# A change to a kernel

A Trainium2 kernel in raw Bass. Each change is traced through the code before it is run; then its result is given, and at the end why.

## The inputs

From the reference program:

~~~python
kernel_name = 'mk_vit_tower_cls_d1_tok_img768_r4_59e121'
~~~

The reference program's inputs, by name, type and shape:

~~~text
x: float32 [4, 3, 512, 192]
cls_tok: float32 [1, 1, 192]
L0_tok_freq_bands: float32 [6]
L0_tok_W: float32 [192, 6912]
L0_attn_norm1_w: float32 [192]
L0_attn_norm2_w: float32 [192]
L0_attn_wq: float32 [192, 512]
L0_attn_wk: float32 [192, 512]
L0_attn_wv: float32 [192, 192]
L0_attn_wo: float32 [192, 192]
L0_attn_bo: float32 [192]
L0_attn_u_param: float32 [8, 64]
L0_attn_v_param: float32 [8, 64]
L0_attn_w_pos: float32 [8, 64, 32]
L0_attn_w1: float32 [192, 384]
L0_attn_b1: float32 [384]
L0_attn_w2: float32 [384, 192]
L0_attn_b2: float32 [192]
L0_ffn_W1_w: float32 [192, 576]
L0_ffn_W1_b: float32 [576]
L0_ffn_W2_w: float32 [192, 192]
L0_ffn_W2_b: float32 [192]
L0_ffn_r_w: float32 [192, 8]
L0_ffn_r_b: float32 [8]
L0_ffn_fc_w: float32 [8, 192, 768]
L0_ffn_fc_b: float32 [8, 768]
L0_ffn_proj_w: float32 [8, 768, 192]
L0_ffn_proj_b: float32 [8, 192]
L0_ffn_ln1_w: float32 [192]
L0_ffn_ln1_b: float32 [192]
L0_ffn_ln2_w: float32 [192]
L0_ffn_ln2_b: float32 [192]
~~~

## The kernel

This version passes the check below. Parts that the changes do not touch are left out, as marked.

~~~python
from contextlib import ExitStack
import numpy as np
import concourse.bass as bass
from concourse import mybir
ALU = mybir.AluOpType
ACT = mybir.ActivationFunctionType
AX = mybir.AxisListType
F32 = mybir.dt.float32
F32R = mybir.dt.float32r
BF16 = mybir.dt.bfloat16
U32 = mybir.dt.uint32
B = 4
N = 512
L = N + 1
D = 192
DC = D // 2
BANDS = 6
XK = 3 * D
PADL = L + 1
HALF = PADL // 2
WINS = 2 * B
TOK = B * PADL
TILE = 103
TILES = [(t * TILE, min(TILE, L - t * TILE)) for t in range(5)]
NT = len(TILES)
H1, DK1, DV1, NPOS = 8, 64, 24, 32
REACH = 256
BASW = 2 * REACH + 2
H2, DH2 = 12, 16
G4 = 4
VW = 32
FF1 = 2 * D
EXPERTS, TOPK, HID = 8, 2, 4 * D
HC = HID // 128
MAGIC = 12582912.0
NO_SIGN = 0x7FFFFFFF
TWO_PI = 6.283185307179586
EPS = 1e-5
BIG = 1e30
UNITS = [(c, f) for c in range(4) for f in range(BANDS)] + [(4, j) for j in range(BANDS // 2)]
NU = len(UNITS)
class Shared:
    pass
def stand_alone(eng, passed):
    eng.sem_inc(passed, 1)
def embed_phase(nc, s):
    NF = 3
    QW = [0, 4, 12, 28, 2 * NU]
# ... lines 49 to 55 left out
    with ExitStack() as ctx:
        sb = lambda n, sh, dt=F32: ctx.enter_context(nc.sbuf_tensor(n, sh, dt))
# ... lines 58 to 90 left out
        @block.gpsimd
        def _(pool):
            pool.memset(zero[:, :], 0.0).then_inc(zero_set, 1)
        @block.vector
        def _(dve):
# ... lines 96 to 128 left out
        def _(act):
            act.wait_ge(set_done, 1)
            with act.Fori(0, B) as b:
                for u in range(NU):
                    act.wait_ge(turn_done, b * NU + u + 1)
                    act.wait_ge(feat_free, b * NU + u + 1)
                    act.activation(feat[:, u % NF, 0, :], turn[:, u % NF, :], ACT.Sin,
                                   scale=TWO_PI).then_inc(sin_done, 1)
                    act.wait_ge(aturn_done, b * NU + u + 1)
                    act.activation(feat[:, u % NF, 1, :], aturn[:, u % NF, :], ACT.Sin,
                                   bias=half_pi[:, :], scale=-TWO_PI).then_inc(cos_done, 1)
# ... lines 140 to 167 left out
def win(t, w):
    return t[0:DC, :, w // 2, (w % 2) * HALF:(w % 2) * HALF + HALF]
def both(ap):
    return ap.unsqueeze(1).broadcast_to([DC, 2, HALF])
def layernorm_phase(nc, s, tag, src, dst):
# ... lines 173 to 176 left out
    with ExitStack() as ctx:
        sb = lambda n, sh, dt=F32: ctx.enter_context(nc.sbuf_tensor(f"{tag}_{n}", sh, dt))
# ... lines 179 to 202 left out
        def _(dve):
            dve.memset(mean_w[:, :], 1.0 / D).then_inc(set_done, 1)
            dve.memset(eps[:, :], EPS).then_inc(set_done, 1)
            for w in range(WINS):
                dve.wait_ge(mean_done, w + 1)
                dve.tensor_tensor(win(dst, w), win(src, w), both(mean[w % 2]), ALU.subtract).then_inc(centered, 1)
            for w in range(WINS):
                dve.wait_ge(root_done, w + 1)
                dve.reciprocal(root[:, w, :], root[:, w, :]).then_inc(inverted, 1)
                dve.wait_ge(inverted, w + 1)
                dve.tensor_tensor(win(dst, w), win(dst, w), both(root[:, w, :]), ALU.mult).then_inc(scaled, 1)
        @block.scalar
        def _(act):
            for w in range(WINS):
                act.wait_ge(centered, w + 1)
                act.activation(win(sq, w), win(dst, w), ACT.Square).then_inc(squared, 1)
            act.wait_ge(set_done, 2)
            for w in range(WINS):
                act.wait_ge(var_done, w + 1)
                act.activation(root[:, w, :], var[w % 2], ACT.Sqrt, bias=eps[:, :]).then_inc(root_done, 1)
def rmsnorm_phase(nc, s, tag, src, weight_cols, dst, spill=None):
# ... lines 224 to 227 left out
    with ExitStack() as ctx:
        sb = lambda n, sh, dt=F32: ctx.enter_context(nc.sbuf_tensor(f"{tag}_{n}", sh, dt))
# ... lines 230 to 237 left out
        def _(sp):
            sp.dma_start(weight[:, :], weight_cols).then_inc(weight_in, 16)
            if spill:
                sp.dma_start(spill[0], spill[1]).then_inc(spilled, 16)
                sp.wait_ge(spilled, 16)
        @block.gpsimd
        def _(pool):
            pool.memset(dst[DC:DC + 1, :, :, :], 1.0).then_inc(set_done, 1)
        @block.tensor
        def _(pe):
            pe.wait_ge(set_done, 3)
            for w in range(WINS):
                pe.wait_ge(squared, w + 1)
                if w >= 2:
                    pe.wait_ge(root_done, w - 1)
                for c in range(2):
                    mm = pe.matmul(ms[w % 2], mean_w[:, :], win(sq, w)[:, c, :], start=c == 0, stop=c == 1)
                mm.then_inc(ms_done, 1)
        @block.vector
        def _(dve):
            dve.memset(mean_w[:, :], 1.0 / D).then_inc(set_done, 1)
            dve.memset(eps[:, :], EPS).then_inc(set_done, 1)
            dve.wait_ge(weight_in, 16)
            for w in range(WINS):
                dve.wait_ge(root_done, w + 1)
                dve.reciprocal(root[:, w, :], root[:, w, :]).then_inc(inverted, 1)
                dve.wait_ge(inverted, w + 1)
                for c in range(2):
                    dve.scalar_tensor_tensor(out=win(dst, w)[:, c, :], in0=win(src, w)[:, c, :],
                                             scalar=weight[:, c:c + 1], in1=root[:, w, :],
                                             op0=ALU.mult, op1=ALU.mult).then_inc(scaled, 1)
        @block.scalar
        def _(act):
            for w in range(WINS):
                act.activation(win(sq, w), win(src, w), ACT.Square).then_inc(squared, 1)
            act.wait_ge(set_done, 3)
            for w in range(WINS):
                act.wait_ge(ms_done, w + 1)
                act.activation(root[:, w, :], ms[w % 2], ACT.Sqrt, bias=eps[:, :]).then_inc(root_done, 1)
def attention_phase(nc, s):
    NG = H1 * NT
    AHEAD = 10
    LAG = 4
    LATE = 3
    RT, MR, TT = 4, 5, LATE + 1
    SLOTS = G4 + 1
    SUMMING = range(G4 * NT + LATE, G4 * NT + LATE + NT)
    score_pair = lambda g: 0 if SUMMING[0] - 1 <= g <= SUMMING[-1] + 1 else g % 2
    last_in_pair = [max([e for e in range(g) if score_pair(e) == score_pair(g)], default=None) for g in range(NG)]
    slot = lambda h: h if h < SLOTS else h - SLOTS
    by_vector = lambda g: g % 4 == 3
    vector_parts = lambda n: n // 4
    scalar_parts = lambda n: n - n // 4
    RING = s.RING
    sem = lambda n: s.sem(f"a_{n}")
    (const_in, merged, merged_out, image_in, made, hi_done, prod_free, copied_k, part1, rest1, part2, part3, stacked) = (
        sem("const_in"), sem("merged"), sem("merged_out"), sem("image_in"), sem("made"), sem("hi_done"),
        sem("prod_free"), sem("copied_k"), sem("part1"), sem("rest1"), sem("part2"), sem("part3"),
        [sem(f"stacked{i}") for i in range(2)])
    (pos_done, pos_out_a, pos_out_d, scores_done, biased, exp_done, flipped, put_a, put_d) = (
        sem("pos_done"), sem("pos_out_a"), sem("pos_out_d"), sem("scores_done"), sem("biased"), sem("exp_done"),
        sem("flipped"), sem("put_a"), sem("put_d"))
    passed = sem("passed")
    stored, bias_in = [sem(f"stored{i}") for i in range(RING)], [sem(f"bias_in{i}") for i in range(MR)]
    (total_inv, weighed, values_done, values_out, wo_done, image_done, pad_set) = (
        sem("total_inv"), sem("weighed"), sem("values_done"), sem("values_out"), sem("wo_done"), sem("image_done"),
        sem("pad_set"))
    PRODS = [("p", 0), ("v", (0, 1)), ("v", (2, 3)), ("v", (4,)), ("q", 0), ("k", 0), ("p", 1)] + [
        (k, p) for p in range(1, H1 // 2) for k in "qk"]
    PROD_PAIR = (3, 1, 0)
    after_product = lambda n: range(max(0, (n - 5) * 2), min(AHEAD, (n - 4) * 2)) if n >= 5 else range(0)
    NP = len(PRODS)
    NHI = 2 + H1 * 2
    with ExitStack() as ctx:
        sb = lambda n, sh, dt=F32: ctx.enter_context(nc.sbuf_tensor(f"a_{n}", sh, dt))
        wq, wk = sb("wq", [DC + 1, 2, H1 * DK1]), sb("wk", [DC + 1, 2, H1 * DK1])
        wv = sb("wv", [DC + 1, 2, H1 * VW])
        wqT = sb("wqT", [DK1, H1, 2, DC + 1])
        wpos = sb("wpos", [DK1, H1, NPOS])
        wqpos = sb("wqpos", [DC + 1, 2, H1 * NPOS])
        wo = sb("wo", [128, 2, D])
        bo = sb("bo", [DC, 2])
        table = sb("table", [3 * NPOS, PADL], BF16)
        h1 = sb("h1", [DC + 1, 2, PADL])
        v = sb("v", [TILE, NT, H1 * VW])
        q = sb("q", [128, H1, PADL], F32R)
        kh, kl = sb("kh", [128, H1, PADL + 2], F32R), sb("kl", [128, H1, PADL + 2], F32R)
        parts = sb("parts", [128, 3, PADL], BF16)
        rest = sb("rest", [128, PADL])
        qpos = sb("qpos", [3 * NPOS, H1, PADL], BF16)
        pos = sb("pos", [TILE, RT, PADL])
        bias = sb("bias", [TILE, MR, PADL])
        scores = sb("scores", [TILE, TT, PADL + 1])
        least, total, inv = sb("least", [TILE, TT]), sb("total", [TILE, TT]), sb("inv", [TILE, TT])
        probsT = sb("probsT", [TILE, SLOTS, NT, PADL])
        on = sb("on", [128, 2, PADL])
        pairs = [(s.bank[2 * i], s.bank[2 * i + 1]) for i in range(4)]
        psum2 = lambda i, rows=128: s.psum[0:rows, 2 * i:2 * i + 2, 0:HALF]
        halves = lambda ap: ap.rearrange("p (w n) -> p w n", w=2)
        block = ctx.enter_context(nc.Block(no_gpsimd_drain=True))
        @block.sync
        def _(sp):
            for dst, src in ((wqT, s.d["a_wqT"]), (wpos, s.d["a_wpos"]), (wv, s.d["a_wv"]), (wq, s.d["a_wq"]), (wk, s.d["a_wk"]),
                             (wo, s.d["a_wo"]), (bo, s.d["a_bo"]), (rest[0:3 * NPOS], s.d["a_table"])):
                sp.dma_start(dst[:], src).then_inc(const_in, 16)
            with sp.Fori(0, B) as b:
                def stack(hg):
                    sp.wait_ge(part3, b * 2 + hg + 1)
                    for j in range(G4):
                        for part in range(3):
                            sp.dma_start(qpos[NPOS * part:NPOS * part + NPOS, hg * G4 + j, :],
                                         parts[NPOS * j:NPOS * j + NPOS, part, :]).then_inc(stacked[hg], 16)
                stack(0)
                for g in range(NG + LAG):
                    if g == 2:
                        stack(1)
                    if g < NG:
                        i0, r = TILES[g % NT]
                        x = g % RING
                        uses = NG // RING
                        if g >= RING:
                            sp.wait_ge(bias_in[(g - RING) % MR], 16 * (b * (NG // MR) + (g - RING) // MR + 1))
                            stand_alone(sp, passed)
                        if by_vector(g):
                            sp.wait_ge(pos_out_d, b * vector_parts(NG) + vector_parts(g + 1))
                        else:
                            sp.wait_ge(pos_out_a, b * scalar_parts(NG) + scalar_parts(g + 1))
                        sp.dma_start(s.shear[x, 0:r, L - 1 - REACH:L - 1 - REACH + PADL],
                                     pos[0:r, g % RT, :]).then_inc(stored[x], 16)
                    if g >= LAG:
                        h = g - LAG
                        i0, r = TILES[h % NT]
                        x = h % RING
                        sp.wait_ge(stored[x], 16 * (b * (NG // RING) + h // RING + 1))
                        stand_alone(sp, passed)
                        if h >= MR:
                            sp.wait_ge(biased, b * NG + (h - MR) + 1)
                        row = s.shear.rearrange("x r c -> x (r c)")[x, L - 1 - i0:L - 1 - i0 + r * (s.PITCH - 1)]
                        sp.dma_start(bias[0:r, h % MR, 0:L],
                                     row.rearrange("(r c) -> r c", r=r)[:, 0:L]).then_inc(bias_in[h % MR], 16)
                sp.wait_ge(biased, (b + 1) * NG)
                stand_alone(sp, passed)
        @block.gpsimd
        def _(pool):
            pool.memset(bias[:, :, L:PADL], -BIG).then_inc(pad_set, 1)
            pool.memset(scores[:, :, PADL:PADL + 1], 0.0).then_inc(pad_set, 1)
            pool.memset(probsT[:, :, :, L:PADL], 1.0).then_inc(pad_set, 1)
            pool.memset(kh[:, :, PADL:PADL + 2].bitcast(F32), 0.0).then_inc(pad_set, 1)
            pool.memset(kl[:, :, PADL:PADL + 2].bitcast(F32), 0.0).then_inc(pad_set, 1)
            with pool.Fori(0, B) as b:
                lo = 0
                for kind, p in PRODS:
                    if kind == "p":
                        pool.wait_ge(rest1, b * 2 + p + 1)
                        if p:
                            pool.wait_ge(stacked[p - 1], 16 * 3 * G4 * (b + 1))
                        stand_alone(pool, passed)
                        pool.tensor_copy(parts[:, 1, :], rest[:, :]).then_inc(part2, 1)
                        pool.wait_ge(part2, b * 2 + p + 1)
                        pool.tensor_tensor(parts[:, 2, :], rest[:, :], parts[:, 1, :], ALU.subtract).then_inc(part3, 1)
                for g in range(NG):
                    pool.wait_ge(total_inv, b * NG + g + 1)
                    stand_alone(pool, passed)
                    row = scores[0:TILES[g % NT][1], g % TT, 0:PADL]
                    pool.tensor_scalar(row, row, inv[0:TILES[g % NT][1], g % TT:g % TT + 1], 1.0, ALU.mult,
                                       ALU.mult).then_inc(weighed, 1)
                pool.wait_ge(stacked[1], 16 * 3 * G4 * (b + 1))
        @block.tensor
        def _(pe):
            pe.wait_ge(const_in, 16 * 8)
            for c in range(2):
                for h in range(H1):
                    mm = pe.matmul(pairs[0][c][0:DC + 1, NPOS * h:NPOS * h + NPOS], wqT[:, h, c, :], wpos[:, h, :],
                                   start=True, stop=True)
            mm.then_inc(merged, 1)
            pe.wait_ge(merged_out, 2)
            pe.sem_inc(image_done, 2)
            with pe.Fori(0, B) as b:
                def product(n):
                    kind, p = PRODS[n]
                    if kind == "v":
                        pe.wait_ge(image_in, b + 1)
                    if n >= 3:
                        pe.wait_ge(prod_free, b * NP + n - 2)
                    elif PROD_PAIR[n] == 0:
                        pe.wait_ge(image_done, b * 2 + 2)
                    for w in range(2):
                        out = pairs[PROD_PAIR[n % 3]][w]
                        for c in range(2):
                            rows = DC + c
                            if kind == "v":
                                if w < len(p):
                                    i0, r = TILES[p[w]]
                                    mm = pe.matmul(out[0:r, 0:H1 * VW], h1[0:rows, c, i0:i0 + r], wv[0:rows, c, :],
                                                   start=c == 0, stop=c == 1)
                            else:
                                wt = {"p": wqpos, "q": wq, "k": wk}[kind]
                                x = s.h1T[0:rows, c, bass.ds(b, 1), w * HALF:w * HALF + HALF].rearrange("p b n -> p (b n)")
                                mm = pe.matmul(out[:, 0:HALF], wt[0:rows, c, 128 * p:128 * p + 128], x,
                                               start=c == 0, stop=c == 1)
                    mm.then_inc(made, 1)
                def wait_position_out(n):
                    if n % NG and not by_vector(n - 1):
                        pe.wait_ge(pos_out_a, b * scalar_parts(NG) + scalar_parts(n))
                    elif n % NG:
                        pe.wait_ge(pos_out_d, b * vector_parts(NG) + vector_parts(n))
                    else:
                        pe.wait_ge(pos_out_a, b * scalar_parts(NG) + scalar_parts(n))
                        pe.wait_ge(pos_out_d, b * vector_parts(NG) + vector_parts(n))
                def position(g):
                    h, t = divmod(g, NT)
                    i0, r = TILES[t]
                    if g == 0:
                        pe.wait_ge(image_done, b * 2 + 2)
                    else:
                        wait_position_out(g)
                    if h % G4 == 0 and t == 0:
                        pe.wait_ge(stacked[h // G4], 16 * 3 * G4 * (b + 1))
                    for w in range(2):
                        mm = pe.matmul(pairs[2][w][0:r, 0:HALF], qpos[:, h, i0:i0 + r],
                                       table[:, w * HALF:w * HALF + HALF], start=True, stop=True)
                    mm.then_inc(pos_done, 1)
                def score(g):
                    h, t = divmod(g, NT)
                    i0, r = TILES[t]
                    if g == 0:
                        pe.wait_ge(prod_free, (b + 1) * NP)
                    if t == 0:
                        pe.wait_ge(copied_k, b * 2 * H1 + 2 * h + 2)
                    if last_in_pair[g] is not None:
                        pe.wait_ge(biased, b * NG + last_in_pair[g] + 1)
                    if g == SUMMING[-1] + 2:
                        pe.wait_ge(values_out, b * 4 + 2)
                    for w in range(2):
                        for k in (kh, kl):
                            mm = pe.matmul(pairs[score_pair(g)][w][0:r, 0:HALF + 1], q[:, h, i0:i0 + r],
                                           k[:, h, w * HALF:w * HALF + HALF + 1], start=k is kh, stop=k is kl)
                    mm.then_inc(scores_done, 1)
                def flip(g):
                    i0, r = TILES[g % NT]
                    pe.wait_ge(weighed, b * NG + g + 1)
                    if g >= 1:
                        pe.wait_ge(put_a, b * NG + g)
                        pe.wait_ge(put_d, b * NG + g)
                    for jb in range(NT):
                        mm = pe.transpose(pairs[3][jb // 3][0:TILE, TILE * (jb % 3):TILE * (jb % 3) + r],
                                          scores[0:r, g % TT, TILE * jb:TILE * jb + TILE], s.ident[0:r, 0:r])
                    mm.then_inc(flipped, 1)
                def values(hg, w, jb, tiles, score_tile):
                    if jb == 0:
                        pe.wait_ge(put_a, b * NG + tiles)
                        pe.wait_ge(put_d, b * NG + tiles)
                        pe.wait_ge(biased, b * NG + score_tile + 1)
                    rows = TILES[jb][1]
                    for k in range(G4):
                        h = hg * G4 + k
                        mm = pe.matmul(pairs[1][w][VW * k:VW * k + VW, 0:HALF], v[0:rows, jb, VW * h:VW * h + VW],
                                       probsT[0:rows, slot(h), jb, w * HALF:w * HALF + HALF],
                                       start=jb == 0, stop=jb == NT - 1, skip_group_check=True)
                    if jb == NT - 1:
                        mm.then_inc(values_done, 1)
                def project(w):
                    pe.wait_ge(values_out, b * 4 + 2 + w + 1)
                    for c in range(2):
                        for hg in range(2):
                            mm = pe.matmul(pairs[2 * c][w][0:DC, 0:HALF], wo[:, hg, DC * c:DC * c + DC],
                                           on[:, hg, w * HALF:w * HALF + HALF], start=hg == 0, stop=hg == 1)
                        if w:
                            mm.then_inc(wo_done, 1)
                for n in range(NP):
                    product(n)
                    for g in after_product(n):
                        position(g)
                for g in range(NG):
                    score(g)
                    if g + AHEAD < NG:
                        position(g + AHEAD)
                    if g in SUMMING:
                        for n in range(2 * (g - SUMMING[0]), 2 * (g - SUMMING[0]) + 2):
                            values(0, n // NT, n % NT, G4 * NT, SUMMING[0] - 2)
                    if g >= LATE:
                        flip(g - LATE)
                flip(NG - 3)
                flip(NG - 2)
                for jb in range(NT):
                    values(1, 0, jb, NG - 2, NG - 1)
                flip(NG - 1)
                wait_position_out(NG)
                project(0)
                for jb in range(NT):
                    values(1, 1, jb, NG, NG - 1)
                project(1)
            pe.wait_ge(image_done, 2 * (B + 1))
        @block.scalar
        def _(act):
            with act.Fori(0, B) as b:
                act.wait_ge(pad_set, 5)
                def position_out(g):
                    act.wait_ge(pos_done, b * NG + g + 1)
                    if g >= RT:
                        x = (g - RT) % RING
                        act.wait_ge(stored[x], 16 * (b * (NG // RING) + (g - RT) // RING + 1))
                    act.copy(halves(pos[:, g % RT, :])[0:TILES[g % NT][1]], psum2(2, TILES[g % NT][1])).then_inc(pos_out_a, 1)
                def put(g):
                    i0, r = TILES[g % NT]
                    act.wait_ge(flipped, b * NG + g + 1)
                    if g == SLOTS * NT:
                        act.wait_ge(values_done, b * 4 + 2)
                    src = s.psum[0:TILE, 6, 0:3 * TILE].rearrange("p (j n) -> p j n", j=3)[:, :, 0:r]
                    act.copy(probsT[:, slot(g // NT), 0:3, i0:i0 + r], src).then_inc(put_a, 1)
                def weigh(g):
                    i0, r = TILES[g % NT]
                    act.wait_ge(biased, b * NG + g + 1)
                    act.activation(scores[0:r, g % TT, 0:PADL], scores[0:r, g % TT, 0:PADL], ACT.Exp,
                                   bias=least[0:r, g % TT:g % TT + 1], scale=-1.0,
                                   accum_out=total[0:r, g % TT:g % TT + 1]).then_inc(exp_done, 1)
                def values_copy(hg, w):
                    act.wait_ge(values_done, b * 4 + hg * 2 + w + 1)
                    act.copy(on[:, hg, w * HALF:w * HALF + HALF], pairs[1][w][:, 0:HALF]).then_inc(values_out, 1)
                for n, (kind, p) in enumerate(PRODS):
                    if kind == "p":
                        act.wait_ge(made, b * NP + n + 1)
                        if p:
                            act.wait_ge(stacked[p - 1], 16 * 3 * G4 * (b + 1))
                        act.copy(halves(parts[:, 0, :]), psum2(PROD_PAIR[n % 3])).then_inc(hi_done, 1)
                    elif kind in "qk":
                        act.wait_ge(made, b * NP + n + 1)
                        for e in range(2):
                            dst = (q if kind == "q" else kh)[0:DK1, 2 * p + e, 0:PADL]
                            act.copy(halves(dst), psum2(PROD_PAIR[n % 3])[DK1 * e:DK1 * e + DK1]).then_inc(hi_done, 1)
                    for g in after_product(n):
                        if not by_vector(g):
                            position_out(g)
                for g in range(NG):
                    weigh(g)
                    if g + AHEAD < NG and not by_vector(g + AHEAD):
                        position_out(g + AHEAD)
                    if g >= LATE:
                        put(g - LATE)
                    if g == SUMMING[-1]:
                        values_copy(0, 0)
                        values_copy(0, 1)
                put(NG - 3)
                put(NG - 2)
                values_copy(1, 0)
                put(NG - 1)
                values_copy(1, 1)
                act.wait_ge(stacked[1], 16 * 3 * G4 * (b + 1))
        @block.vector
        def _(dve):
            dve.wait_ge(merged, 1)
            dve.tensor_copy(wqpos[:, :, :], s.psum[0:DC + 1, 0:2, 0:H1 * NPOS]).then_inc(merged_out, 1)
            dve.wait_ge(const_in, 16 * 8)
            dve.tensor_copy(table[:, :], rest[0:3 * NPOS, :]).then_inc(merged_out, 1)
            dve.wait_ge(merged_out, 2)
            dve.wait_ge(pad_set, 5)
            with dve.Fori(0, B) as b:
                dve.tensor_copy(h1[:, :, :], s.h1T[:, :, bass.ds(b, 1), :].rearrange("p c b n -> p c (b n)")).then_inc(image_in, 1)
                def position_out(g):
                    dve.wait_ge(pos_done, b * NG + g + 1)
                    if g >= RT:
                        x = (g - RT) % RING
                        dve.wait_ge(stored[x], 16 * (b * (NG // RING) + (g - RT) // RING + 1))
                    r = TILES[g % NT][1]
                    dve.tensor_copy(halves(pos[:, g % RT, :])[0:r], psum2(2, r)).then_inc(pos_out_d, 1)
                hi, lo = 0, 0
                for n, (kind, p) in enumerate(PRODS):
                    if n:
                        for g in after_product(n - 1):
                            if by_vector(g):
                                position_out(g)
                    dve.wait_ge(made, b * NP + n + 1)
                    if kind == "v":
                        for w, t in enumerate(p):
                            r = TILES[t][1]
                            out = dve.tensor_copy(v[0:r, t, :], pairs[PROD_PAIR[n % 3]][w][0:r, 0:H1 * VW])
                    elif kind == "p":
                        hi += 1
                        dve.wait_ge(hi_done, b * NHI + hi)
                        if p:
                            dve.wait_ge(part3, b * 2 + p)
                        out = dve.tensor_tensor(halves(rest[:, :]), psum2(PROD_PAIR[n % 3]), halves(parts[:, 0, :]), ALU.subtract)
                        out.then_inc(rest1, 1)
                        out = None
                        dve.wait_ge(rest1, b * 2 + p + 1)
                        dve.sem_inc(prod_free, 1)
                        continue
                    else:
                        for e in range(2):
                            h = 2 * p + e
                            hi += 1
                            dve.wait_ge(hi_done, b * NHI + hi)
                            first = (q if kind == "q" else kh)[0:DK1, h, 0:PADL]
                            second = q[DK1:128, h, 0:PADL] if kind == "q" else kl[0:DK1, h, 0:PADL]
                            out = dve.tensor_tensor(halves(second), psum2(PROD_PAIR[n % 3])[DK1 * e:DK1 * e + DK1],
                                                    halves(first.bitcast(F32)), ALU.subtract)
                            if kind == "k":
                                out.then_inc(s.lo_done, 1)
                                lo += 1
                                dve.tensor_copy(kh[DK1:128, h, 0:PADL], kh[0:DK1, h, 0:PADL].bitcast(F32)).then_inc(copied_k, 1)
                                dve.wait_ge(s.lo_done, b * H1 + lo)
                                out = dve.tensor_copy(kl[DK1:128, h, 0:PADL], kl[0:DK1, h, 0:PADL].bitcast(F32))
                                out.then_inc(copied_k, 1)
                        if kind == "k":
                            dve.sem_inc(prod_free, 1)
                            continue
                    out.then_inc(prod_free, 1)
                def add_bias(g):
                    i0, r = TILES[g % NT]
                    dve.wait_ge(scores_done, b * NG + g + 1)
                    dve.wait_ge(bias_in[g % MR], 16 * (b * (NG // MR) + g // MR + 1))
                    if g >= TT:
                        dve.wait_ge(flipped, b * NG + g - TT + 1)
                    stand_alone(dve, passed)
                    dve.tensor_tensor_reduce(halves(scores[0:r, g % TT, 0:PADL]), psum2(score_pair(g), r),
                                             halves(bias[0:r, g % MR, :]), -1.0 / 8, BIG, ALU.add, ALU.min,
                                             least[0:r, g % TT:g % TT + 1]).then_inc(biased, 1)
                def put(g):
                    i0, r = TILES[g % NT]
                    dve.wait_ge(flipped, b * NG + g + 1)
                    if g == SLOTS * NT:
                        dve.wait_ge(values_done, b * 4 + 2)
                    src = s.psum[0:TILE, 7, 0:2 * TILE].rearrange("p (j n) -> p j n", j=2)[:, :, 0:r]
                    dve.tensor_copy(probsT[:, slot(g // NT), 3:5, i0:i0 + r], src).then_inc(put_d, 1)
                def invert(g):
                    dve.wait_ge(exp_done, b * NG + g + 1)
                    rows = slice(0, TILES[g % NT][1])
                    dve.reciprocal(inv[rows, g % TT:g % TT + 1], total[rows, g % TT:g % TT + 1]).then_inc(total_inv, 1)
                for g in range(NG):
                    add_bias(g)
                    if g >= 1:
                        invert(g - 1)
                    if g + AHEAD < NG and by_vector(g + AHEAD):
                        position_out(g + AHEAD)
                    if g >= LATE:
                        put(g - LATE)
# ... lines 674 to 676 left out
                for c in range(2):
                    dve.wait_ge(wo_done, b * 2 + c + 1)
                    y = s.yT[:, c, bass.ds(b, 1), :].rearrange("p b (w n) -> p (b w) n", w=2)
                    dve.scalar_tensor_tensor(out=y, in0=psum2(2 * c, DC), scalar=bo[:, c:c + 1], in1=y,
                                             op0=ALU.add, op1=ALU.add).then_inc(image_done, 1)
                dve.wait_ge(part3, b * 2 + 2)
def mlp_phase(nc, s):
# ... lines 684 to 686 left out
    MC = FF1 // 128
    with ExitStack() as ctx:
        sb = lambda n, sh, dt=F32: ctx.enter_context(nc.sbuf_tensor(f"m_{n}", sh, dt))
# ... lines 690 to 693 left out
        def _(sp):
            for dst, src in ((w1, s.d["m_w1"]), (w2, s.d["m_w2"]), (b2, s.d["m_b2"])):
                sp.dma_start(dst[:], src).then_inc(const_in, 16)
            sp.dma_start(s.hT[:, :, :, :], s.h_kept).then_inc(kept_in, 16)
        @block.tensor
        def _(pe):
            pe.wait_ge(const_in, 48)
            def up(w):
                if w >= 2:
                    pe.wait_ge(gelu_done, (w - 1) * MC)
                for m in range(MC):
                    for c in range(2):
                        mm = pe.matmul(s.bank[3 * (w % 2) + m][:, 0:HALF], w1[0:DC + c, c, 128 * m:128 * m + 128],
                                       s.h1T[0:DC + c, c, w // 2, (w % 2) * HALF:(w % 2) * HALF + HALF],
                                       start=c == 0, stop=c == 1)
                    mm.then_inc(up_done, 1)
            def down(w):
                pe.wait_ge(gelu_done, (w + 1) * MC)
                if w >= 1:
                    pe.wait_ge(added, 2 * w)
                for c in range(2):
                    for m in range(MC):
                        mm = pe.matmul(s.bank[6 + c][0:DC, 0:HALF], w2[:, m, DC * c:DC * c + DC],
                                       hidden[:, w % 2, m, :], start=m == 0, stop=m == MC - 1)
                    mm.then_inc(down_done, 1)
# ... lines 719 to 724 left out
        def _(act):
            for w in range(WINS):
                for m in range(MC):
                    act.wait_ge(up_done, w * MC + m + 1)
                    if w >= 2:
                        act.wait_ge(down_done, 2 * (w - 1))
                    act.activation(hidden[:, w % 2, m, :], s.bank[3 * (w % 2) + m][:, 0:HALF], ACT.Gelu).then_inc(gelu_done, 1)
        @block.vector
        def _(dve):
            dve.wait_ge(const_in, 48)
            dve.wait_ge(kept_in, 16)
            for w in range(WINS):
                for c in range(2):
                    y, h = win(s.yT, w)[:, c, :], win(s.hT, w)[:, c, :]
                    dve.wait_ge(down_done, 2 * w + c + 1)
                    dve.scalar_tensor_tensor(out=y, in0=s.bank[6 + c][0:DC, 0:HALF], scalar=b2[:, c:c + 1], in1=y,
                                             op0=ALU.add, op1=ALU.add).then_inc(added, 1)
                    dve.wait_ge(added, 2 * w + c + 1)
                    dve.tensor_tensor(h, h, y, ALU.add).then_inc(summed, 1)
def channel_attention_phase(nc, s):
# ... lines 745 to 752 left out
    SCALE = -1.0 / float(np.sqrt(np.float32(L)))
    with ExitStack() as ctx:
        sb = lambda n, sh, dt=F32: ctx.enter_context(nc.sbuf_tensor(f"c_{n}", sh, dt))
# ... lines 756 to 766 left out
        scratch = nc.dram_tensor("turned_over", [B, D * L], F32).ap()
        psum2 = lambda i, n=128: s.psum[0:n, 2 * i:2 * i + 2, 0:HALF]
        halves = lambda ap: ap.rearrange("p (w n) -> p w n", w=2)
        block = ctx.enter_context(nc.Block(no_gpsimd_drain=True))
        @block.sync
        def _(sp):
            for dst, src in ((w1, s.d["c_w1"]), (w2, s.d["c_w2"]), (b2, s.d["c_b2"]), (mask, s.d["c_mask"])):
                sp.dma_start(dst[:], src).then_inc(const_in, 16)
            with sp.Fori(0, B) as b:
                for c in range(2):
# ... lines 777 to 838 left out
        def _(act):
            with act.Fori(0, B) as b:
                for c in range(2):
                    act.wait_ge(v_done, b * 2 + c + 1)
                    act.copy(halves(vT[:, c, :]), psum2(1 + c, DC)).then_inc(v_out, 1)
                for c in range(2):
                    act.wait_ge(masked, b * 2 + c + 1)
                    act.activation(weights[:, c, :], weights[:, c, :], ACT.Exp, bias=least[:, c:c + 1], scale=-1.0,
                                   accum_out=total[:, c:c + 1]).then_inc(exp_done, 1)
                for c in range(2):
                    act.wait_ge(o_done, b * 2 + c + 1)
                    act.copy(halves(oT[:, c, :]), psum2(1 + c, DC)).then_inc(o_out, 1)
                act.wait_ge(stored, 2 * 16 * (b + 1))
        @block.vector
        def _(dve):
# ... lines 854 to 856 left out
            with dve.Fori(0, B) as b:
# ... lines 858 to 862 left out
                for c in range(2):
                    dve.wait_ge(gram_done, b * 2 + c + 1)
                    stand_alone(dve, passed)
                    dve.tensor_tensor_reduce(weights[:, c, :], s.bank[6 + c][0:DC, 0:DC], mask[:, :], SCALE, BIG,
                                             ALU.add, ALU.min, least[:, c:c + 1]).then_inc(masked, 1)
                for c in range(2):
                    dve.wait_ge(exp_done, b * 2 + c + 1)
# ... lines 870 to 875 left out
            with dve.Fori(0, B) as b:
# ... lines 877 to 880 left out
                for c in range(2):
                    dve.wait_ge(out_done, b * 2 + c + 1)
                    y = s.yT[:, c, bass.ds(b, 1), :].rearrange("p b (w n) -> p (b w) n", w=2)
                    dve.scalar_tensor_tensor(out=y, in0=psum2(2 + c, DC), scalar=b2[:, c:c + 1], in1=y,
                                             op0=ALU.add, op1=ALU.add).then_inc(added, 1)
def global_norm_phase(nc, s, tag, t, weight_cols, bias_cols):
# ... lines 887 to 891 left out
    COUNT = B * L * D
    with ExitStack() as ctx:
        sb = lambda n, sh, dt=F32: ctx.enter_context(nc.sbuf_tensor(f"{tag}_{n}", sh, dt))
# ... lines 895 to 903 left out
        def _(sp):
            sp.dma_start(weight[:, :], weight_cols).then_inc(const_in, 16)
            sp.dma_start(bias[:, :], bias_cols).then_inc(const_in, 16)
        @block.tensor
        def _(pe):
            pe.wait_ge(set_done, 3)
            pe.wait_ge(summed, B)
            pe.matmul(m_ps, mean_w[:, :], sums[:, :], start=True, stop=True).then_inc(mean_done, 1)
            pe.wait_ge(squared, B)
            pe.matmul(v_ps, var_w[:, :], squares[:, :], start=True, stop=True).then_inc(var_done, 1)
# ... lines 914 to 938 left out
        def _(act):
            act.wait_ge(mean_out, 2)
            for b in range(B):
                act.activation(sq[:, :, b, :], t[0:DC, :, b, 0:L], ACT.Square, bias=neg_mean[:, :],
                               accum_out=squares[:, b:b + 1]).then_inc(squared, 1)
            act.wait_ge(mean_out, 3)
            act.activation(rstd[:, :], rstd[:, :], ACT.Sqrt, bias=eps[:, :]).then_inc(root_done, 1)
            act.wait_ge(shift_b, 1)
            act.activation(t[0:DC, 0, :, :], t[0:DC, 0, :, :], ACT.Identity, bias=shift[:, 0:1],
                           scale=scale[:, 0:1]).then_inc(normed, 1)
def experts_phase(nc, s):
# ... lines 950 to 959 left out
    with ExitStack() as ctx:
        sb = lambda n, sh, dt=F32: ctx.enter_context(nc.sbuf_tensor(f"e_{n}", sh, dt))
# ... lines 962 to 974 left out
        hidden = sb("hidden", [128, TOPK, HC, PADL])
        psum2 = lambda i, n=128: s.psum[0:n, 2 * i:2 * i + 2, 0:HALF]
        halves = lambda ap: ap.rearrange("p (w n) -> p w n", w=2)
        block = ctx.enter_context(nc.Block(no_gpsimd_drain=True))
        @block.sync
# ... lines 980 to 1031 left out
        def _(act):
            act.wait_ge(negated, 1)
            act.activation(every[:, :], score[:, :], ACT.Exp, bias=neg[:, :], accum_out=total[:, :]).then_inc(exp_done, 1)
            act.activation(gate[:, :], top[:, :], ACT.Exp, bias=neg[:, :]).then_inc(exp_done, 1)
            with act.Fori(0, B) as b:
                for k in range(TOPK):
                    for m in range(HC):
                        n = k * HC + m
                        act.wait_ge(hidden_done, b * TOPK * HC + n + 1)
                        act.activation(halves(hidden[:, k, m, :]), psum2(n % 2), ACT.Gelu_apprx_tanh).then_inc(gelu_done, 1)
                act.wait_ge(out_done, (b + 1) * 2 * TOPK)
        @block.vector
        def _(dve):
# ... lines 1045 to 1051 left out
            dve.wait_ge(scores_out, 1)
            dve.max(top[:, :], score[:, :]).then_inc(ranked, 1)
            dve.wait_ge(ranked, 1)
            dve.max_index(index[:, :], top[:, :], score[:, :]).then_inc(indexed, 1)
# ... lines 1056 to 1064 left out
            with dve.Fori(0, B) as b:
# ... lines 1066 to 1068 left out
                for k in range(TOPK):
# ... lines 1070 to 1077 left out
                    for c in range(2):
                        dve.wait_ge(based, b * 2 * TOPK + 2 * k + 2)
                        dve.wait_ge(out_done, b * 2 * TOPK + 2 * k + c + 1)
                        yw = y(c).rearrange("p b (w n) -> p (b w) n", w=2)
                        dve.scalar_tensor_tensor(out=yw, in0=psum2(2 + c, DC), scalar=g(k), in1=yw,
                                                 op0=ALU.mult, op1=ALU.add).then_inc(added, 1)
def output_phase(nc, s):
    sem = lambda n: s.sem(f"o_{n}")
    summed, flipped, copied = sem("summed"), sem("flipped"), sem("copied")
    ROWS = 4
    stored = [sem(f"stored{i}") for i in range(ROWS)]
    with ExitStack() as ctx:
        rows = ctx.enter_context(nc.sbuf_tensor("o_rows", [TILE, ROWS, D], F32))
# ... lines 1091 to 1093 left out
        def _(dve):
            for b in range(B):
                dve.tensor_tensor(s.yT[:, :, b, :], s.yT[:, :, b, :], s.hT[:, :, b, :], ALU.add).then_inc(summed, 1)
        @block.tensor
        def _(pe):
            for n, (b, i0, r) in enumerate(where):
                pe.wait_ge(summed, b + 1)
                if n >= 2:
                    pe.wait_ge(copied, n - 1)
                for c in range(2):
                    mm = pe.transpose(s.bank[n % 2][0:r, DC * c:DC * c + DC], s.yT[:, c, b, i0:i0 + r], s.ident[0:DC, 0:DC])
                mm.then_inc(flipped, 1)
        @block.scalar
        def _(act):
            for n, (b, i0, r) in enumerate(where):
                act.wait_ge(flipped, n + 1)
                if n >= ROWS:
                    act.wait_ge(stored[n % ROWS], 16 * (n // ROWS))
                act.copy(rows[0:r, n % ROWS, :], s.bank[n % 2][0:r, 0:D]).then_inc(copied, 1)
        @block.sync
        def _(sp):
            for n, (b, i0, r) in enumerate(where):
                sp.wait_ge(copied, n + 1)
                sp.dma_start(s.out[b, i0:i0 + r, :], rows[0:r, n % ROWS, :]).then_inc(stored[n % ROWS], 16)
            for i in range(ROWS):
                sp.wait_ge(stored[i], 16 * (len(where) // ROWS))
def program(nc, d, upto=99, dump=None):
    with ExitStack() as ctx:
        s = Shared()
        s.d, s.out = d, d["out"]
        sb = lambda n, sh, dt=F32: ctx.enter_context(nc.sbuf_tensor(n, sh, dt))
        in_use = []
        def semaphore(name):
            in_use.append(nc.alloc_semaphore(name=name))
            return in_use[-1]
        def free_semaphores():
            nc.clear_and_free_semaphores(in_use)
            in_use.clear()
            nc.all_engine_barrier()
        s.sem = semaphore
        s.psum = ctx.enter_context(nc.psum_tensor("psum", [128, 8, 512], F32))
        s.bank = [s.psum[:, i, :] for i in range(8)]
        s.ident = sb("ident", [128, 128])
        s.RING, s.PITCH = 20, 2 * L
        s.shear = nc.dram_tensor("shear", [s.RING, TILE + 1, s.PITCH], F32).ap()
        s.h_kept = nc.dram_tensor("h_kept", [DC, 2, B, PADL], F32).ap()
        s.lo_done = s.sem("lo_done")
        s.yT = sb("yT", [DC, 2, B, PADL])
        s.h1T = ctx.enter_context(nc.sbuf_tensor("h1T", [DC + 1, 2, B, PADL], F32))
        with nc.sbuf_tensor("hT", [DC, 2, B, PADL], F32) as s.hT:
# ... lines 1144 to 1155 left out
        s.hT = ctx.enter_context(nc.sbuf_tensor("h_again", [DC, 2, B, PADL], F32))
# ... lines 1157 to 1168 left out
def position_table():
    half = NPOS // 2
    rate = np.exp(np.log(np.float32((L + 1) / 2)) / np.float32(half)).astype(np.float32)
    width = rate ** np.arange(1, half + 1, dtype=np.float32)
    assert REACH <= width[-1] < REACH + 1
    d = np.arange(-REACH, REACH + 1, dtype=np.float32)
    near = (np.abs(d)[None] <= width[:, None]).astype(np.float32)
    t = np.zeros((3, NPOS, PADL), np.float32)
    t[:, :half, :L] = near
    t[:, half:, :L] = near * np.sign(d)
    return t.reshape(3 * NPOS, PADL)
def layouts(i):
# ... lines 1181 to 1192 left out
    for u, (c, f) in enumerate(UNITS):
        if c < 4:
            wT[u] = w[128 * c:128 * c + 128, f].transpose(1, 0, 2)
            freq[:, u] = fr[f]
        else:
            for half, g in ((0, f), (1, f + BANDS // 2)):
                wT[u, :, 64 * half:64 * half + 64] = w[512:, g].transpose(1, 0, 2)
# ... lines 1200 to 1205 left out
    def with_row(k, row, m):
        t = np.zeros((DC + 1, 2, m), f32)
        t[:DC] = np.asarray(k).reshape(2, DC, m).transpose(1, 0, 2)
        t[DC, 1] = row
        return t
    a["a_wq"] = with_row(i["L0_attn_wq"], np.asarray(i["L0_attn_u_param"]).ravel(), H1 * DK1)
    a["a_wk"] = with_row(i["L0_attn_wk"], 0, H1 * DK1)
    wv = np.zeros((D, H1, VW), f32)
    wv[:, :, :DV1] = np.asarray(i["L0_attn_wv"]).reshape(D, H1, DV1)
    a["a_wv"] = with_row(wv.reshape(D, H1 * VW), 0, H1 * VW)
    wqT = np.zeros((DK1, H1, 2, DC + 1), f32)
    wqT[:, :, :, :DC] = np.asarray(i["L0_attn_wq"]).reshape(2, DC, H1, DK1).transpose(3, 2, 0, 1)
    wqT[:, :, 1, DC] = np.asarray(i["L0_attn_v_param"]).T
    a["a_wqT"] = wqT
    a["a_wpos"] = np.asarray(i["L0_attn_w_pos"]).transpose(1, 0, 2)
    wo = np.zeros((2, G4, VW, D), f32)
    wo[:, :, :DV1] = np.asarray(i["L0_attn_wo"]).reshape(2, G4, DV1, D)
    a["a_wo"] = wo.reshape(2, 128, D).transpose(1, 0, 2)
    a["a_bo"] = cols("L0_attn_bo")
# ... lines 1225 to 1244 left out
def kernel(**inputs):
    import concourse.bacc as bacc
    from concourse.bass_utils import run_bass_kernel_spmd
    nc = bacc.Bacc("TRN2", target_bir_lowering=False, num_devices=1)
    arrays, d = {}, {}
    for name, a in layouts(inputs).items():
        arrays[f"in_{name}_dram"] = a
        d[name] = nc.dram_tensor(f"in_{name}_dram", a.shape, mybir.dt.from_np(a.dtype), kind="ExternalInput").ap()
    d["out"] = nc.dram_tensor("out_0_dram", (B, L, D), F32, kind="ExternalOutput").ap()
    program(nc, d)
    r = run_bass_kernel_spmd(nc, [arrays], core_ids=[0])
    return r.results[0]["out_0_dram"]
~~~

## The check

Each version is built for the chip and then run in the instruction-level simulator with its race detector on. The run must end, and the outputs must be finite and agree with the reference within bounds. A version can fail by a data race, a semaphore race, a deadlock, NaN or inf, wrong values, a read of memory that it has not written, or a refusal by the build. The simulator fills memory that was never written with NaN and refuses most reads of bytes that still belong to an earlier tile.

## Change 1, to the kernel above

~~~diff
--- before.py
+++ after.py
@@ -285,9 +285,9 @@
     score_pair = lambda g: 0 if SUMMING[0] - 1 <= g <= SUMMING[-1] + 1 else g % 2
     last_in_pair = [max([e for e in range(g) if score_pair(e) == score_pair(g)], default=None) for g in range(NG)]
     slot = lambda h: h if h < SLOTS else h - SLOTS
-    by_vector = lambda g: g % 4 == 3
-    vector_parts = lambda n: n // 4
-    scalar_parts = lambda n: n - n // 4
+    by_vector = lambda g: g % 2 == 1
+    vector_parts = lambda n: n // 2
+    scalar_parts = lambda n: n - n // 2
     RING = s.RING
     sem = lambda n: s.sem(f"a_{n}")
     (const_in, merged, merged_out, image_in, made, hi_done, prod_free, copied_k, part1, rest1, part2, part3, stacked) = (
@@ -305,7 +305,7 @@
     PRODS = [("p", 0), ("v", (0, 1)), ("v", (2, 3)), ("v", (4,)), ("q", 0), ("k", 0), ("p", 1)] + [
         (k, p) for p in range(1, H1 // 2) for k in "qk"]
     PROD_PAIR = (3, 1, 0)
-    after_product = lambda n: range(max(0, (n - 5) * 2), min(AHEAD, (n - 4) * 2)) if n >= 5 else range(0)
+    after_product = lambda n, w: [g for g in [2 * (n - 5) + w] if 0 <= g < AHEAD]
     NP = len(PRODS)
     NHI = 2 + H1 * 2
     with ExitStack() as ctx:
@@ -349,7 +349,7 @@
                                          parts[NPOS * j:NPOS * j + NPOS, part, :]).then_inc(stacked[hg], 16)
                 stack(0)
                 for g in range(NG + LAG):
-                    if g == 2:
+                    if g == 6:
                         stack(1)
                     if g < NG:
                         i0, r = TILES[g % NT]
@@ -389,11 +389,8 @@
                 for kind, p in PRODS:
                     if kind == "p":
                         pool.wait_ge(rest1, b * 2 + p + 1)
-                        if p:
-                            pool.wait_ge(stacked[p - 1], 16 * 3 * G4 * (b + 1))
+                        pool.wait_ge(part2, b * 2 + p + 1)
                         stand_alone(pool, passed)
-                        pool.tensor_copy(parts[:, 1, :], rest[:, :]).then_inc(part2, 1)
-                        pool.wait_ge(part2, b * 2 + p + 1)
                         pool.tensor_tensor(parts[:, 2, :], rest[:, :], parts[:, 1, :], ALU.subtract).then_inc(part3, 1)
                 for g in range(NG):
                     pool.wait_ge(total_inv, b * NG + g + 1)
@@ -435,7 +432,10 @@
                                 x = s.h1T[0:rows, c, bass.ds(b, 1), w * HALF:w * HALF + HALF].rearrange("p b n -> p (b n)")
                                 mm = pe.matmul(out[:, 0:HALF], wt[0:rows, c, 128 * p:128 * p + 128], x,
                                                start=c == 0, stop=c == 1)
-                    mm.then_inc(made, 1)
+                        if w:
+                            mm.then_inc(made, 1)
+                        for g in after_product(n, w):
+                            position(g)
                 def wait_position_out(n):
                     if n % NG and not by_vector(n - 1):
                         pe.wait_ge(pos_out_a, b * scalar_parts(NG) + scalar_parts(n))
@@ -506,8 +506,6 @@
                             mm.then_inc(wo_done, 1)
                 for n in range(NP):
                     product(n)
-                    for g in after_product(n):
-                        position(g)
                 for g in range(NG):
                     score(g)
                     if g + AHEAD < NG:
@@ -554,20 +552,32 @@
                 def values_copy(hg, w):
                     act.wait_ge(values_done, b * 4 + hg * 2 + w + 1)
                     act.copy(on[:, hg, w * HALF:w * HALF + HALF], pairs[1][w][:, 0:HALF]).then_inc(values_out, 1)
+                hi = 0
                 for n, (kind, p) in enumerate(PRODS):
+                    whole = psum2(PROD_PAIR[n % 3])
                     if kind == "p":
                         act.wait_ge(made, b * NP + n + 1)
                         if p:
                             act.wait_ge(stacked[p - 1], 16 * 3 * G4 * (b + 1))
-                        act.copy(halves(parts[:, 0, :]), psum2(PROD_PAIR[n % 3])).then_inc(hi_done, 1)
+                        act.copy(halves(parts[:, 0, :]), whole).then_inc(hi_done, 1)
+                        hi += 1
+                        act.wait_ge(rest1, b * 2 + p + 1)
+                        act.copy(parts[:, 1, :], rest[:, :]).then_inc(part2, 1)
                     elif kind in "qk":
                         act.wait_ge(made, b * NP + n + 1)
                         for e in range(2):
                             dst = (q if kind == "q" else kh)[0:DK1, 2 * p + e, 0:PADL]
-                            act.copy(halves(dst), psum2(PROD_PAIR[n % 3])[DK1 * e:DK1 * e + DK1]).then_inc(hi_done, 1)
-                    for g in after_product(n):
-                        if not by_vector(g):
-                            position_out(g)
+                            act.copy(halves(dst), whole[DK1 * e:DK1 * e + DK1]).then_inc(hi_done, 1)
+                            hi += 1
+                        if kind == "k":
+                            for e in range(2):
+                                h = 2 * p + e
+                                act.wait_ge(hi_done, b * NHI + hi - 1 + e)
+                                act.copy(kh[DK1:128, h, 0:PADL], kh[0:DK1, h, 0:PADL].bitcast(F32)).then_inc(copied_k, 1)
+                    for w in range(2):
+                        for g in after_product(n, w):
+                            if not by_vector(g):
+                                position_out(g)
                 for g in range(NG):
                     weigh(g)
                     if g + AHEAD < NG and not by_vector(g + AHEAD):
@@ -603,7 +613,7 @@
                 hi, lo = 0, 0
                 for n, (kind, p) in enumerate(PRODS):
                     if n:
-                        for g in after_product(n - 1):
+                        for g in after_product(n - 1, 0) + after_product(n - 1, 1):
                             if by_vector(g):
                                 position_out(g)
                     dve.wait_ge(made, b * NP + n + 1)
@@ -634,7 +644,6 @@
                             if kind == "k":
                                 out.then_inc(s.lo_done, 1)
                                 lo += 1
-                                dve.tensor_copy(kh[DK1:128, h, 0:PADL], kh[0:DK1, h, 0:PADL].bitcast(F32)).then_inc(copied_k, 1)
                                 dve.wait_ge(s.lo_done, b * H1 + lo)
                                 out = dve.tensor_copy(kl[DK1:128, h, 0:PADL], kl[0:DK1, h, 0:PADL].bitcast(F32))
                                 out.then_inc(copied_k, 1)
~~~

### Trace

1. The hunks, in order:
   - `by_vector`, `vector_parts` and `scalar_parts` go from every fourth tile to every odd tile. This touches `pos_out_a`, `pos_out_d` and the readers of pair 2 (banks 4, 5).
   - `after_product(n, w)` now yields at most one tile.
   - SP issues `stack(1)` at g == 6 instead of 2. This touches `qpos`, `parts` and `stacked[1]`.
   - Pool loses its `stacked` wait and the copy into `parts[:, 1]`; it now waits on `part2`.
   - PE calls `position(g)` inside `product`, after each w. `made` is incremented at w = 1, and the outer position loop is gone.
   - ACT gains the `parts[:, 1]` copy (`part2`), a `hi` count, and the `kh[DK1:128]` copies with `copied_k`.
   - DVE's position list is concatenated, and its `kh` upper copy with its increment is removed.

2. Counts. Tiles 0..n-1 hold n//2 odd and n-n//2 even ones. For n = 1: scalar 1, vector 0. For n = 3: 2 and 1. For n = 40: 20 and 20. `wait_position_out(n)` selects the engine of tile n-1, and SP selects by g with count g+1. At n = NG both engines are waited on. The counts agree across images.

3. `after_product`: n=5 gives 0, 1; n=6 gives 2, 3; n=9 gives 8, 9; n=10 gives 10 and 11, both excluded. All AHEAD = 10 tiles are issued once, in order, on PE, ACT and DVE alike. Does `made` still mark the final matmul? For `("v", (4,))`, w = 1 issues none, so `mm` is still the last w = 0 matmul, as needed. For n >= 5, `position` has its own local `mm`, so product's variable is untouched.

4. Can the interleaving lock up?
   - position(0) sits before `made` of product 5. It waits on `image_done`, which rests on the previous image (at first on PE's own `sem_inc`), and on `stacked[0]`, which rests only on product 0.
   - position(1) follows that `made`. ACT copies k, then drains tile 0.
   - position(2) sits before `made` of product 6 and waits on `pos_out_d` >= 1. DVE's `position_out(1)` precedes its wait for that `made`.
   - position(3) wants `pos_out_a` 2. ACT reaches tile 2 after `rest1` = 2, which DVE gives after tile 1, `made` 7, `hi_done` and `part3` 1.
   - position(4) wants `pos_out_d` 2, from tile 3 at the head of DVE's n = 7.
   - position(9) follows product 9.

   No cycle appears here.

5. SP and `stack(1)`. `position_out(9)` needs `stored[5]`, issued at SP's g = 5, before `stack(1)`. Tile 10 needs `stored[6]`, after it, and tile 10 is produced only at `score(0)`. `stack(1)` waits `part3` = 2b+2, produced from product 6. The bias loads before g = 6 reach h = 1 and need no `biased`. position(20) at score(10) is the first to need `stacked[1]`. This order is live.

6. `parts` and `rest`. Was the removed Pool wait on `stacked[0]` needed before p = 1 rewrites `parts[:, 2]`? ACT waits `stacked[0]` before its p = 1 copies. Its `part2` increment follows, and Pool waits `part2`, so the order carries over. For the next image's p = 0, ACT and Pool both end with a `stacked[1]` wait. `rest` is rewritten by DVE after `part3`, which follows Pool's read and, through `part2`, ACT's read. ACT reads `rest` after `rest1`. Each hazard is covered.

7. ACT's new operands. `parts[:, 1, :]` is SBUF bf16 from fp32 SBUF, and `kh` is SBUF to SBUF with F32R output, as in its other copies. The `hi` values over one image are: p0 1, q0 3, k0 5, p1 6, and 18 at the end, equal to NHI. For k0 the waits are 4 for e = 0 and 5 for e = 1, the counts after the first and second `kh` low copies. The RAW on ACT has its semaphore. The upper half of `kh` from the previous image is free because `made` is incremented by PE after all earlier scores, and matmuls complete in program order per the Trainium skill's TensorE page.

8. PSUM. Positions write banks 4 and 5; products use banks 6/7, 2/3 and 0/1. Each position waits for the preceding drain, and tile 0 waits `image_done`. The `hi_done` order between ACT and DVE over one head is unchanged. No new bank overlap is seen.

9. `copied_k`. PE waits `pe.wait_ge(copied_k, b * 2 * H1 + 2 * h + 2)`. Formerly both increments for each head came from DVE, alternating kh0, kl0, kh1, kl1, so value 2 meant head 0 complete. Now ACT increments for kh and DVE for kl. For k0, ACT issues low0, low1, kh0, kh1; DVE issues lo0, kl0, lo1, kl1. Nothing orders kh1 against kl0: the kh copies wait only on `hi_done`, and the kl copies only on `hi_done` and `lo_done`. The value 2 may therefore be kh0+kl0, kh0+kh1 or kl0+kl1.

10. Does another wait protect the data? `score(0)` first waits `prod_free` = (b+1)*13. DVE's last `sem_inc` follows its wait for lo7, so kl0..kl6 have finished (its queue is strict FIFO). DVE had also seen `hi_done` 18, after ACT's kh0..kh5. So when PE waits for 2, at least 13 increments have landed and head 0 is safe. At h = 1 (g = 5), flips 0 and 1 have passed; they need `weighed`, `total_inv` and `exp_done`, hence ACT's `weigh`, behind all kh copies. Likewise `biased` follows kl7 on DVE. No stale `kh` or `kl` is read, so the values should be right.

11. Does that remove the semaphore race? The wait at 2 is still aimed at an intermediate value of a counter that two engines raise without mutual order. Even h = 6's value of 14 could be kl0..kl7 plus kh0..kh5. By the check's wording, this is a wait that different increments can meet. The other two-engine counter in print that gets waited on in this style, `set_done` in `rmsnorm_phase`, is waited at its total of 3. `passed` is never waited on. `copied_k` is the only one with partial thresholds. What remains uncertain is whether the detector credits the earlier `prod_free` ordering, which makes the threshold already satisfied.

12. Weighing. Liveness, `parts`, `pos` slots and PSUM close. The lines left out in the DVE tail (674 to 676) are not part of the change. The one irregularity is `copied_k`, split between ACT and DVE with waits at 2h+2. The forecast is a reported semaphore race, met at `score(0)` in the first image. If the detector accepts the indirect order, the version would pass, held up by `pe.wait_ge(prod_free, (b + 1) * NP)`.

Verdict before the run: it fails with a semaphore race (chance of passing: 36 in 100).

### Result

The version passed the check.

## Why change 1 passed

A near version failed with a data race:

~~~text
PsumBankConflict: PSUM bank conflict (core 0): DVE READ(psum) and the earlier Activation READ(psum) both use PSUM bank 0, partitions 0-31, and nothing orders them: the earlier instruction is Activation instruction #255 and engine DVE is only synchronized with Activation instructions through #253.
Prior Instruction I-3223 : ACT TensorCopy out=[dt.float32r@a_kh_set+264192:[[4128, 64], [1, 514]]] in=[dt.float32@psum_set:[[4096, 64], [512, 2], [1, 257]]]  update:S[a_copied_k]++1
[cut]
~~~

From that version to this one:

~~~diff
--- before.py
+++ after.py
@@ -561,4 +561,5 @@
                             act.wait_ge(stacked[p - 1], 16 * 3 * G4 * (b + 1))
                         act.copy(halves(parts[:, 0, :]), whole).then_inc(hi_done, 1)
+                        hi += 1
                         act.wait_ge(rest1, b * 2 + p + 1)
                         act.copy(parts[:, 1, :], rest[:, :]).then_inc(part2, 1)
@@ -568,8 +569,10 @@
                             dst = (q if kind == "q" else kh)[0:DK1, 2 * p + e, 0:PADL]
                             act.copy(halves(dst), whole[DK1 * e:DK1 * e + DK1]).then_inc(hi_done, 1)
+                            hi += 1
                         if kind == "k":
                             for e in range(2):
-                                dst = kh[DK1:128, 2 * p + e, 0:PADL]
-                                act.copy(halves(dst), whole[DK1 * e:DK1 * e + DK1]).then_inc(copied_k, 1)
+                                h = 2 * p + e
+                                act.wait_ge(hi_done, b * NHI + hi - 1 + e)
+                                act.copy(kh[DK1:128, h, 0:PADL], kh[0:DK1, h, 0:PADL].bitcast(F32)).then_inc(copied_k, 1)
                     for w in range(2):
                         for g in after_product(n, w):
@@ -646,5 +649,4 @@
                                 out.then_inc(copied_k, 1)
                         if kind == "k":
-                            dve.wait_ge(copied_k, b * 2 * H1 + 4 * p + 4)
                             dve.sem_inc(prod_free, 1)
                             continue
~~~

The easiest place to break was ACT's added copy into `kh[DK1:128]`. In the near version it read `whole[DK1 * e:...]`, the same PSUM as DVE's `dve.tensor_tensor(halves(second), psum2(...)...)`. The message names an ACT copy into `a_kh`, starting at partition 64, that reads PSUM bank 0. DVE was synchronized only through #253. The DVE read is likely the e = 0 subtract, which waits only for the first low copy. The near version's wait on `copied_k` at `4 * p + 4` came after both subtracts, so it could protect only the later `prod_free`.

The deciding rule is in the message and in the Trainium skill's PSUM page: two engines may not touch one bank and 32-partition quadrant unordered, even when both read.

Here the source is `kh[0:DK1, h, 0:PADL].bitcast(F32)`, in SBUF. For k0, `act.wait_ge(hi_done, b * NHI + hi - 1 + e)` waits for 4 and then 5, so each low half has landed; the counted `p` copy makes those numbers right. ACT's PSUM reads now end with the low copies, which `hi_done` covers. While DVE subtracts e = 0, ACT's second low copy reads partitions 64 to 127, which are other quadrants.

The split `copied_k` is safe as well: 13 increments are ordered before `score(0)`, and all 16 before h = 1.

On a chip. No chip run of this version is shown, and a pass in the simulator leaves that open.

The trace in hindsight. Step 11 went wrong. It says a wait at 2 "is still aimed at an intermediate value of a counter that two engines raise without mutual order". It let the bare threshold outweigh step 10, which had already shown the waits to be redundant. `pe.wait_ge(prod_free, (b + 1) * NP)` orders kl0 to kl6 and kh0 to kh5, 13 increments, before the wait for 2. Its example for h = 6 is false: before `score(5)`, `weighed` covers every kh copy and `biased` covers kl7, so all 16 are in. Step 11 also rests on "the check's wording", but the check only names a semaphore race and does not define it, and step 12 built its forecast on that.

Step 11 also calls `copied_k` the only counter with partial thresholds raised by two engines. `image_done` is another: PE adds 2, DVE adds the rest, and `b * 2 + 2` is awaited.

Step 8 settled the ACT and DVE side of PSUM in one sentence, on `hi_done`, and never said that the new copy's SBUF source is what avoids the bank conflict, though step 7 had noted that source.

To carry over. When increments of one semaphore are split between two engines, count those already ordered before each wait by earlier waits, and, if they do not already reach the value waited for, check that each increment the wait does not count is ordered after the wait or after the increments it counts. When a copy moves to another engine, check whether its source is a PSUM quadrant that the first engine still reads.
